# A change to a kernel

A Trainium2 kernel in raw Bass. Each change is traced through the code before it is run; then its result is given, and at the end why.

## The inputs

From the reference program:

~~~python
kernel_name = 'mk_decoder_preln_d1_seqx_r8_83f4bb'
~~~

The reference program's inputs, by name, type and shape:

~~~text
x: float32 [64, 64, 128]
ctx_768: float32 [64, 64, 96]
L0_attn_key: float32 [4, 256, 128]
L0_attn_value: float32 [4, 256, 128]
L0_attn_in_proj_weight: float32 [384, 128]
L0_attn_out_proj_weight: float32 [128, 128]
L0_xattn_Wq: float32 [128, 128]
L0_xattn_bq: float32 [128]
L0_xattn_Wk: float32 [96, 128]
L0_xattn_bk: float32 [128]
L0_xattn_Wv: float32 [96, 128]
L0_xattn_bv: float32 [128]
L0_xattn_W1: float32 [128, 256]
L0_xattn_b1: float32 [256]
L0_xattn_W2: float32 [256, 128]
L0_xattn_b2: float32 [128]
L0_ffn_wq: float32 [128, 128]
L0_ffn_wk: float32 [128, 128]
L0_ffn_wv: float32 [128, 128]
L0_ffn_wo: float32 [128, 128]
L0_ffn_w_router: float32 [128, 8]
L0_ffn_wg: float32 [8, 128, 384]
L0_ffn_wu: float32 [8, 128, 384]
L0_ffn_wd: float32 [8, 384, 128]
L0_ffn_g1: float32 [128]
L0_ffn_g2: float32 [128]
~~~

## The kernel

This version passes the check below. Parts that the changes do not touch are left out, as marked.

~~~python
from contextlib import ExitStack
import numpy as np
import concourse.bass as bass
from concourse import mybir
F32 = mybir.dt.float32
BF16 = mybir.dt.bfloat16
I32 = mybir.dt.int32
ALU = mybir.AluOpType
ACT = mybir.ActivationFunctionType
AX = mybir.AxisListType
P = 128
BATCH, SEQ, E, CE = 64, 64, 128, 96
HEADS, D = 16, 8
TOKENS = BATCH * SEQ
TILE, SUB = 512, 4
TILES = TOKENS // TILE
SUBS = TOKENS // P
EXPERTS, HIDDEN = 8, 384
HC = HIDDEN // P
FF = 256
W_GATE, W_UP, W_DOWN = 0, HIDDEN, 2 * HIDDEN
# ... lines 22 to 33 stand in the diff
SLOTS = 4
GROUPS = HEADS // SLOTS
ROWS = P // GROUPS
# ... lines 37 to 49 stand in the diff
def by_slot(w):
# ... lines 51 to 53 left out
def constants():
# ... lines 55 to 68 left out
    c[:, C_SIN:C_SIN + SEQ] = np.tile(np.repeat(np.sin(emb).T, SLOTS, axis=0), (GROUPS, 1))
    q, k = np.arange(P)[:, None] % SEQ, np.arange(SEQ)[None, :]
# ... lines 71 to 79 stand in the diff
JOBS = sorted(((t, k) for t in range(TILES) for k in range(KINDS)), key=lambda x: 3 * x[0] + 10 * x[1])
N_JOBS = len(JOBS)
TILE_OF, KIND_OF = [t for t, _ in JOBS], [k for _, k in JOBS]
JOB_OF = {x: n for n, x in enumerate(JOBS)}
DISTANCE = 4
assert all(JOB_OF[t, k + 1] - JOB_OF[t, k] >= DISTANCE for t in range(TILES) for k in range(KINDS - 1))
STEPS = {
# ... lines 87 to 92 left out
    -1: {SELF: (((), ()), (("oT",), ("wo",)), ((), ()), ((), ())),
         CROSS: (((), ()), (("oT",), ("h0",)), (("h1",), ()), (("ff",), ())),
# ... lines 95 to 105 stand in the diff
def first_steps():
    for name in ("st", "ap", "xT", "k", "q", "v"):
        yield name, 0
# ... lines 109 to 117 stand in the diff
            following = (n, p + 1) if p < SUB - 1 else (n + 1, 0)
            if following[0] < N_JOBS:
# ... lines 120 to 132 left out
        self.c, self.bank = c, c % BANKS
    def filled(self):
        return self.c + 1
    def drained(self):
        return self.c // BANKS + 1
# ... lines 138 to 153 left out
USES, NORMS = count_uses()
# ... lines 155 to 159 left out
def wait(eng, sem, value):
    if value > 0:
        eng.wait_ge(sem, value)
# ... lines 163 to 165 left out
def _build(nc, ctx, a, out):
    def sb(name, shape, dt=F32):
        return ctx.enter_context(nc.sbuf_tensor(name, shape, dt))
    def sem(name):
        return ctx.enter_context(nc.semaphore(name))
    const = sb("const", [P, C_ALL])
    ident = const[:, C_ID:C_ID + P]
# ... lines 173 to 189 left out
    small = sb("small", [P, 16])
# ... lines 191 to 199 stand in the diff
    rboth = [sb(f"rboth{r}", [P, SUB]) for r in range(2)]
# ... lines 201 to 204 left out
    oT = sb("oT", [P, TILE])
    h1T = sb("h1T", [P, 2, TILE])
    hT = sb("hT", [P, TILE])
    qT = [sb(f"qT{r}", [P, TILE]) for r in range(2)]
    kS = [sb(f"kS{r}", [P, TILE]) for r in range(2)]
    room = [sb(f"room{r}", [P, HEADS * TILE]) for r in range(2)]
    xs = [room[0][:, HALF * TILE + t * TILE:HALF * TILE + (t + 1) * TILE].rearrange("p (s e) -> p s e", s=SUB)
# ... lines 212 to 216 left out
    probsT = [sb(f"probsT{r}", [P, HEADS // 2, P]) for r in range(2)]
# ... lines 218 to 266 stand in the diff
    ps_o, ps_g = ring[0:2]
# ... lines 268 to 272 left out
    pool_const = sem("pool_const")
# ... lines 274 to 285 left out
    ring_filled = sem("ring_filled")
    ring_drained = [sem(f"ring_drained{r}") for r in range(BANKS)]
# ... lines 288 to 291 left out
    normed = sem("normed")
    third_rows = sem("third_rows")
    b2_added = sem("b2_added")
# ... lines 295 to 313 stand in the diff
    xbT_filled, xbT_copied = sem("xbT_filled"), sem("xbT_copied")
    gu_filled, tanh_ready, gated, h_ready = sem("gu_filled"), sem("tanh_ready"), sem("gated"), sem("h_ready")
# ... lines 316 to 430 stand in the diff
    def later(eng, sem_, value):
        if value > 0:
            eng.wait_ge(sem_, value)
    def there(i, c):
        return 0 <= i * UNROLL + c < USED
    g_bank = [banks[:, r, 0:HIDDEN] for r in range(2)]
    u_bank = [banks[:, 2 + r, 0:HIDDEN] for r in range(2)]
# ... lines 438 to 446 stand in the diff
            sl = slice(t * SUBS // PARTS, (t + 1) * SUBS // PARTS)
            for k in range(2):
                y_k = y_dram[k * TOKENS:(k + 1) * TOKENS].rearrange("(p s) e -> p s e", p=P)
                sp.dma_start(y_both[k][:, sl, :], y_k[:, sl, :]).then_inc(y_loaded[t], 16)
        for t in range(TILES):
# ... lines 452 to 494 stand in the diff
        pe.wait_ge(experts_loaded, 16 * (2 + HC))
        def expert(i, c):
            j = i * UNROLL + c
            at = expert_at[0:1, j:j + 1]
# ... lines 499 to 502 left out
        def rows_T(i, c):
# ... lines 504 to 510 stand in the diff
            pe.wait_ge(w_copied, j + 1)
# ... lines 512 to 530 left out
        def step(i, c):
            e = expert(i, c)
            if there(i, c + 3):
                rows_T(i, c + 3)
            if there(i, c + 2):
                gate_up(i, c + 2)
            down(i, c, e)
        blocks(step)
    def experts_act(act):
# ... lines 540 to 547 left out
        def rows_out(i, c):
# ... lines 549 to 551 left out
            nc.scalar.activation(xbT[c % 2], x_bank, ACT.Copy).then_inc(xbT_copied, 1)
        def tanh(i, c):
            j, r = i * UNROLL + c, c % 2
            act.wait_ge(gu_filled, j + 1)
# ... lines 556 to 562 stand in the diff
# ... lines 563 to 567 left out
        def step(i, c):
            if there(i, c + 3):
                rows_out(i, c + 3)
                hold_weights(i, c + 3)
            if there(i, c + 2):
                tanh(i, c + 2)
        blocks(step)
    def experts_dve(dve):
        V = nc.vector
        def gate(i, c):
# ... lines 578 to 582 left out
            V.tensor_tensor(hh[r], th[r], u_bank[r], ALU.mult).then_inc(h_ready, 1)
        def copy_y(i, c):
# ... lines 585 to 591 stand in the diff
            if there(i, c + 2):
# ... lines 593 to 618 stand in the diff
    c_t = a["ctx_768"].rearrange("b q e -> (b q) e").rearrange("(t s p) e -> t p s e", s=SUB, p=P)
    out_t = out.rearrange("b q e -> (b q) e").rearrange("(t s p) e -> t p s e", s=SUB, p=P)
    def column(name, lo=0):
        return a[name][lo:lo + P].rearrange("(p o) -> p o", o=1)
# ... lines 623 to 625 left out
    def _(sp):
# ... lines 627 to 632 left out
        first = [(w_given[:, 0:3, :], a["L0_attn_in_proj_weight"].rearrange("(k p) e -> p k e", p=P)),
                 (const[:], a["const"]), (w_given[:, 3, :], a["L0_attn_out_proj_weight"])]
        assert len(first) == N_FIRST_LOADS
        load_x(0)
        for dst, src in first:
# ... lines 638 to 651 left out
        for dst, src in loads:
            sp.dma_start(dst, src).then_inc(weights_loaded, 16)
        def spread_keys(n):
# ... lines 655 to 659 left out
            if KIND_OF[n] == ROTARY:
                sp.wait_ge(k_rotated, TILE_OF[n] + 1)
            else:
                u = used("k", n)
# ... lines 664 to 675 stand in the diff
            sp.dma_start(w_exp[:, :, W_UP:W_DOWN], a["L0_ffn_wu"].rearrange("x p h -> p x h"))\
# ... lines 677 to 689 left out
        for n in range(N_JOBS):
            if n + 2 < N_JOBS:
# ... lines 692 to 702 stand in the diff
        mm = nc.tensor.matmul
# ... lines 704 to 723 left out
        def transposes(ps_g, src, rows=P):
            for s in range(SUB):
                last = nc.tensor.transpose(ps_g[0:rows, s * P:(s + 1) * P], src[:, s, :], ident)
            return last
# ... lines 728 to 734 left out
        def drained(u):
            pe.wait_ge(ring_drained[u.bank], u.drained())
        def free(u):
            wait(pe, ring_drained[u.bank], u.drained() - 1)
        def use(name, n):
# ... lines 740 to 752 left out
            elif name in ("wo", "h0", "h1"):
                drained(used("oT", n))
            elif name == "ff":
                drained(used("h0", n))
# ... lines 757 to 762 stand in the diff
            if name == "xT":
                last = transposes(ps_g, xh)
            elif name == "cT":
                last = transposes(ps_g, cin[t % 2], CE)
# ... lines 767 to 773 stand in the diff
                    last = mm(ps_g[:, s * P:(s + 1) * P], oT[:, s * P:(s + 1) * P], w, start=True, stop=True)
# ... lines 775 to 782 left out
# ... lines 783 to 788 stand in the diff
                last = values(ps_g, src, w)
# ... lines 790 to 850 left out
# ... lines 851 to 862 stand in the diff
        def exps(n, p):
            pair = n * SUB + p
            if pair >= 2:
                act.wait_ge(ring_filled, used("att", *divmod(pair - 2, SUB)).filled())
# ... lines 867 to 888 left out
# ... lines 889 to 897 stand in the diff
            v = vbd[n % 2][:].rearrange("p (k c) -> p k c", c=2 * (D + 1))
            ps = ring[u.bank][:].rearrange("p (k c) -> p k c", c=D)
            for q in range(2):
                rows = slice(SEQ * q, SEQ * q + SEQ)
                last = nc.scalar.activation(v[rows, :, q * (D + 1):q * (D + 1) + D], ps[rows], ACT.Copy)
            last.then_inc(ring_drained[u.bank], 1)
        def use(name, n):
            kind, r = KIND_OF[n], n % 2
            if name == "ap":
                apply(n)
            elif name == "ap2":
# ... lines 909 to 915 stand in the diff
                values_out(u, n)
                return
            if name == "k":
                wait(act, kbd_loaded[r], 16 * SLOTS * (n // 2))
            act.wait_ge(ring_filled, u.filled())
            ps_g = ring[u.bank]
# ... lines 922 to 947 left out
        first = first_steps()
# ... lines 949 to 963 left out
        nc.scalar.activation(w_turned[:], turned, ACT.Copy).then_inc(setup_drained, 1)
        act.wait_ge(setup_filled, 3)
        nc.scalar.activation(w_f[:, 3:5, :], turned, ACT.Copy).then_inc(setup_drained, 1)
        walk(steps, nothing, nothing, nothing, exps)
# ... lines 968 to 978 stand in the diff
        def shift_scores(n, p):
            pair = n * SUB + p
            dve.wait_ge(scores_ready, pair + 1)
            V.reduce_max(rmax[p % 2][:].rearrange("p (g k) -> p g k", g=GROUPS), ps_s, AX.X).then_inc(rmax_ready, 1)
# ... lines 983 to 1012 left out
        def use(name, n):
            kind, t = KIND_OF[n], TILE_OF[n]
            if name == "st":
                if kind == SELF:
                    dve.wait_ge(x_loaded[t], 16)
                else:
                    u = used("wo" if kind == CROSS else "ff", JOB_OF[t, kind - 1])
                    dve.wait_ge(ring_drained[u.bank], u.drained())
                stats_of(NORMS["st", n], xs[t])
            elif name == "st2":
# ... lines 1023 to 1029 stand in the diff
                elif name == "wo" and kind == ROTARY:
                    wait(dve, base_ready, t)
# ... lines 1032 to 1037 left out
                ps_g = ring[u.bank]
                drained = ring_drained[u.bank]
                by_sub = ps_g[:].rearrange("p (s e) -> p s e", s=SUB)
                if name == "ff" or name == "wo" and kind == SELF:
# ... lines 1042 to 1050 stand in the diff
                     .then_inc(drained, 1)
# ... lines 1052 to 1056 left out
        first = first_steps()
        for name, n in first:
            use(name, n)
            if name == "ap":
# ... lines 1061 to 1068 stand in the diff
        V.tensor_copy(in_slots(w_xqk[0:CE, 1, :]), by_slot(w_x[0:CE, 1, :]))
        V.tensor_copy(in_slots(ident_slots[:]), by_slot(ident))
        for k in range(2):
            V.tensor_scalar(in_slots(w_f[:, k, :]), by_slot(w_given_f[:, k, :]), cols[:, 5:6], None, ALU.mult)
# ... lines 1073 to 1082 stand in the diff
    def _(pool):
        G = nc.gpsimd
# ... lines 1085 to 1091 left out
        def step(out_, x, y, op, last=None):
            wait(pool, pool_step, count[0])
            ins = G.tensor_tensor(out_, x, y, op)
            ins.then_inc(pool_step, 1)
            count[0] = count[0] + 1
            if last is not None:
                pool.wait_ge(pool_step, count[0])
                pool.sem_inc(last, 1)
# ... lines 1100 to 1127 left out
        def use(name, n):
# ... lines 1129 to 1133 left out
            elif name == "ap" and kind == CROSS:
                pool.wait_ge(normed, NORMS["st", n])
# ... lines 1136 to 1143 stand in the diff
                if name == "kr":
                    wait(pool, kbd_loaded[r], 16 * SLOTS * (n // 2))
                    G.tensor_tensor(kS[r][:], rope[:, 2, :], rope[:, 3, :], ALU.add).then_inc(k_rotated, 1)
# ... lines 1147 to 1151 left out
        first = first_steps()
# ... lines 1153 to 1160 left out
        for r in range(2):
            v = vbd[r][:].rearrange("p (k c) -> p k c", c=2 * (D + 1))
            for q in range(2):
                rows = slice(SEQ * q, SEQ * q + SEQ)
                last = G.memset(v[rows, :, q * (D + 1) + D:q * (D + 1) + D + 1], 1.0)
        last.then_inc(pool_const, 1)
        pool.wait_ge(pool_const, 1)
        G.memset(kbd[0][:, SLOTS // 2:, :], 0.0).then_inc(keys_cleared[0], 1)
# ... lines 1169 to 1176 stand in the diff
          "L0_xattn_W1", "L0_xattn_b1", "L0_xattn_W2", "L0_xattn_b2",
# ... lines 1178 to 1193 left out
~~~

## The check

Each version is built for the chip and then run in the instruction-level simulator with its race detector on. The run must end, and the outputs must be finite and agree with the reference within bounds. A version can fail by a data race, a semaphore race, a deadlock, NaN or inf, wrong values, a read of memory that it has not written, or a refusal by the build. The simulator fills memory that was never written with NaN and refuses most reads of bytes that still belong to an earlier tile. The race detector takes semaphore waits and drains, with what follows from them, as order. Queue order serves between TensorE's matmuls and transposes, except in the row-tile case below; on another engine it does not order a compute instruction's write after an earlier compute instruction's read, whatever the distance. It also counts as data races, when nothing orders them, two engines on one PSUM bank and 32-partition quadrant, reads included; two matmuls from different row tiles of one tiling mode into one bank and quadrant; and two Pool instructions in which different Q7 cores both read or both write the same 16 partitions, the cores being counted from each operand's start partition. A wait on an engine's compute instruction covers its earlier compute instructions. Most reads of SBUF or PSUM bytes last written under another tensor's name are refused, padding included.

## Change 1, to the kernel above

~~~diff
--- before.py
+++ after.py
@@ -22,12 +22,11 @@
 W_ALL = W_DOWN + HC * E
 USED = (2 * TOKENS + EXPERTS * (P - 1)) // P
 BLOCKS = USED + 1
-CHOICES = 2 * SUBS
-CHUNK = 16
 UNROLL = 8
+DUMMIES = USED - 2 * TOKENS // P
+REGION = TOKENS // P + 1
+ROW = E + 2
 HELD = 4
-TURNS = BLOCKS // UNROLL
-assert BLOCKS == TURNS * UNROLL
 SCALE = float(D) ** -0.5
 VW = HEADS * (D + 1)
 HALF = HEADS // 2
@@ -37,13 +36,11 @@
 QUARTER = P // 4
 BANKS = 4
 C_ID, C_ROT, C_LOW, C_COS, C_SIN, C_MASK, C_IOTA, C_BLK = 0, 128, 256, 384, 448, 512, 576, 584
-C_COL = C_BLK + BLOCKS
-C_SPARE = C_COL + 1
-C_WIDE = C_SPARE + BLOCKS
-C_HEAD = C_WIDE + P
-C_ALL = C_HEAD
+C_ROW = C_BLK + BLOCKS
+C_PAD = C_ROW + 2 * SUBS
+C_ALL = C_PAD + EXPERTS + DUMMIES
 N_FIRST_LOADS, N_LOADS = 3, 18
-EXPORT = 2 * 16
+MOVED = 2 * SUB * 16
 def slot_row(c):
     h, d = divmod(c, D)
     return h // SLOTS * ROWS + d * SLOTS + h % SLOTS
@@ -71,9 +68,10 @@
     c[:, C_MASK:C_MASK + SEQ] = np.where(k > q, -1e30, 0.0)
     c[:, C_IOTA:C_IOTA + EXPERTS] = np.arange(EXPERTS)
     c[:, C_BLK:C_BLK + BLOCKS] = np.arange(BLOCKS)
-    c[:, C_COL] = np.arange(P)
-    c[:, C_SPARE:C_SPARE + BLOCKS] = 2 * TOKENS + P * np.arange(BLOCKS)[None, :] + np.arange(P)[:, None]
-    c[:, C_WIDE:C_WIDE + P] = np.arange(P)
+    p, sub = np.arange(P)[:, None], np.arange(SUBS)[None, :]
+    for k in range(2):
+        c[:, C_ROW + k * SUBS:C_ROW + (k + 1) * SUBS] = k * TOKENS + p * SUBS + sub
+    c[:, C_PAD:C_PAD + EXPERTS + DUMMIES] = 2 * TOKENS + P * np.arange(EXPERTS + DUMMIES)[None, :] + p
     return c
 SELF, CROSS, ROTARY = range(3)
 KINDS = 3
@@ -95,11 +93,15 @@
          ROTARY: (((), ()), (("oT",), ("wo", "st2")), ((), ("ap2",)), ((), ("hT",)))},
     -2: {SELF: (((), ()), ((), ()), ((), ()), ((), ())),
          CROSS: (((), ()), ((), ()), ((), ()), ((), ())),
-         ROTARY: (((), ("lg",)), ((), ()), ((), ()), ((), ()))},
+         ROTARY: (((), ("lg",)), ((), ("rk",)), ((), ("s0",)), ((), ("s1",)))},
+    -3: {SELF: (((), ()), ((), ()), ((), ()), ((), ())),
+         CROSS: (((), ()), ((), ()), ((), ()), ((), ())),
+         ROTARY: (((), ()), ((), ("s2", "s3")), ((), ()), ((), ()))},
 }
-NOT_ON_PE = ("st", "ap", "ap3", "st2", "ap2")
+MOVES = ("s0", "s1", "s2", "s3")
+NOT_ON_PE = ("st", "ap", "ap3", "st2", "ap2") + MOVES
 def steps_at(n, p, place):
-    for away in (-2, -1, 1, 2):
+    for away in (-3, -2, -1, 1, 2):
         if 0 <= n + away < N_JOBS:
             for name in STEPS[away][KIND_OF[n + away]][p][place]:
                 yield name, n + away
@@ -109,9 +111,19 @@
     for name in ("st", "ap", "xT", "k"):
         yield name, 1
 def last_steps():
-    yield "lg", N_JOBS - 2
-    for name in ("oT", "wo", "st2", "ap2", "hT", "lg"):
-        yield name, N_JOBS - 1
+    last = N_JOBS - 1
+    yield "lg", last - 1
+    yield "s2", last - 2
+    yield "s3", last - 2
+    yield "oT", last
+    yield "wo", last
+    yield "rk", last - 1
+    yield "st2", last
+    yield "ap2", last
+    for name in MOVES:
+        yield name, last - 1
+    for name in ("hT", "lg", "rk") + MOVES:
+        yield name, last
 def walk(steps, scores, shift, attend, exps):
     for n in range(N_JOBS):
         for p in range(SUB):
@@ -191,9 +203,9 @@
     fres = [sb(f"fres{r}", [P, SUB, E]) for r in range(4)]
     cin = [sb(f"cin{r}", [P, SUB, CE]) for r in range(2)]
     xh = sb("xh", [P, SUB, E])
-    hn = sb("hn", [P, SUB, E])
+    moved = [sb(f"moved{r}", [P, 2, SUB, ROW]) for r in range(2)]
+    hn = [moved[r][:, 0, :, 0:E] for r in range(2)]
     hres = sb("hres", [P, SUB, E])
-    base = sb("base", [P, SUB, E])
     stats = sb("stats", [P, SUB, 6])
     mv = [sb(f"mv{r}", [P, SUB, 2]) for r in range(2)]
     rstd = [sb(f"rstd{r}", [P, SUB]) for r in range(2)]
@@ -218,49 +230,45 @@
     rmax = [sb(f"rmax{r}", [P, HEADS]) for r in range(2)]
     rden = [sb(f"rden{r}", [P, HEADS]) for r in range(2)]
     att = [sb(f"att{r}", [P, SUB, E]) for r in range(2)]
-    lg_all = sb("lg_all", [P, SUBS, EXPERTS])
     ones = sb("ones", [P, P])
-    wide_b = sb("wide_b", [P, P], BF16)
     warm = sb("warm", [P, 1])
-    big = EXPERTS * SUBS
-    spare, route = room[0][:], room[1][:]
-    def grid(k):
-        return route[:, k * big:(k + 1) * big].rearrange("p (s e) -> p s e", e=EXPERTS)
-    oh0, oh1, sel3, less, keyed, second, scan0, scan1, rank = [grid(k) for k in range(9)]
-    sel = route[:, 2 * big:3 * big]
-    line = [route[:, 9 * big + k * SUBS:9 * big + (k + 1) * SUBS] for k in range(9)]
-    top0, top1, idx0, idx1, gap, w1st, wsum = line[:7]
-    weight0, weight1 = sb("weight0", [P, SUBS]), sb("weight1", [P, SUBS])
-    pos_f = sb("pos_f", [P, CHOICES])
-    pos_i = sb("pos_i", [P, 3, CHOICES], I32)
-    row_f, blk_f = sb("row_f", [P, CHOICES]), sb("blk_f", [P, CHOICES])
-    found = sb("found", [P, 7, BLOCKS])
-    gather_rows = sb("gather_rows", [P, BLOCKS], I32)
-    scatter_rows = sb("scatter_rows", [P, BLOCKS], I32)
-    counts_i = sb("counts_i", [P, EXPERTS], I32)
-    blocks_i = sb("blocks_i", [P, EXPERTS], I32)
-    blocks_f = sb("blocks_f", [P, 3, EXPERTS])
-    first_row = sb("first_row", [P, EXPERTS])
+    logits = sb("logits", [P, SUB, EXPERTS])
+    top = sb("top", [P, 2, SUB])
+    first_at = sb("first_at", [P, 2, SUB])
+    less, keyed, second = [sb(name, [P, SUB, EXPERTS]) for name in ("less", "keyed", "second")]
+    chosen = sb("chosen", [P, 2, SUB, EXPERTS])
+    sel = sb("sel", [P, SUB, EXPERTS])
+    carried = sb("carried", [P, SUB + 1, EXPERTS])
+    at_expert = sb("at_expert", [P, 2, SUB, EXPERTS])
+    pos_f = sb("pos_f", [P, 2, SUB])
+    pos_i = [sb(f"pos_i{r}", [P, 2, SUB], I32) for r in range(2)]
+    gap, w1st, wsum = [sb(name, [P, SUB]) for name in ("gap", "w1st", "wsum")]
+    region_at = sb("region_at", [P, EXPERTS])
+    last_row = sb("last_row", [P, EXPERTS])
+    pad_at = sb("pad_at", [1, EXPERTS], I32)
+    counts_i = sb("counts_i", [1, EXPERTS], I32)
+    blocks_i = sb("blocks_i", [1, EXPERTS], I32)
+    blocks_f = sb("blocks_f", [1, 4, EXPERTS])
     expert_at = sb("expert_at", [1, BLOCKS], I32)
-    past = route[0:1, 12 * big:12 * big + BLOCKS * EXPERTS].rearrange("p (j e) -> p j e", e=EXPERTS)
-    past_sum = route[0:1, 15 * big:15 * big + BLOCKS]
+    base_at = sb("base_at", [1, BLOCKS], I32)
+    past = sb("past", [1, 2, BLOCKS, EXPERTS])
+    past_sum = sb("past_sum", [1, 3, BLOCKS])
+    pads = room[0][:, SLOTS * TILE:SLOTS * TILE + (EXPERTS + DUMMIES) * ROW].rearrange("p (k c) -> p k c", c=ROW)
+    spare = room[1][:]
     def spare_pair(at, n):
         return [spare[:, at + r * n:at + (r + 1) * n] for r in range(2)]
-    xb = [spare[:, r * P:(r + 1) * P] for r in range(UNROLL)]
-    yb = [spare[:, (UNROLL + r) * P:(UNROLL + r + 1) * P] for r in range(UNROLL)]
-    xbT = spare_pair(2 * UNROLL * P, P)
-    th, hh = [spare_pair(2 * (UNROLL + 1) * P + 2 * k * HIDDEN, HIDDEN) for k in range(2)]
-    held_at = 2 * (UNROLL + 1) * P + 4 * HIDDEN
+    xb = [spare[:, r * ROW:(r + 1) * ROW] for r in range(UNROLL)]
+    yb_at = UNROLL * ROW
+    yb = [spare[:, yb_at + r * P:yb_at + (r + 1) * P] for r in range(UNROLL)]
+    xbT_at = yb_at + UNROLL * P
+    xbT = spare_pair(xbT_at, P)
+    th, hh = [spare_pair(xbT_at + 2 * P + 2 * k * HIDDEN, HIDDEN) for k in range(2)]
+    held_at = xbT_at + 2 * P + 4 * HIDDEN
     w_held = [spare[:, held_at + r * W_DOWN:held_at + (r + 1) * W_DOWN] for r in range(HELD)]
     y_both = [spare[:, k * SUBS * E:(k + 1) * SUBS * E].rearrange("p (s e) -> p s e", e=E) for k in range(2)]
-    residual = route[:, 16 * big:].rearrange("p (s e) -> p s e", e=E)
-    row_hot = route[:, 16 * big:].bitcast(BF16).rearrange("p (m r) -> p m r", r=P)
-    half_blk = CHOICES * BLOCKS // 2
-    blk_hot = spare[:, 0:half_blk].bitcast(BF16).rearrange("p (m j) -> p m j", j=BLOCKS)
-    blk_code = spare[:, half_blk:3 * half_blk].bitcast(BF16).rearrange("p (m t j) -> p m t j", t=2, j=BLOCKS)
-    hn_dram = nc.dram_tensor("hn_dram", [P, SUBS, E], F32).ap()
-    base_dram = nc.dram_tensor("base_dram", [P, SUBS, E], F32).ap()
-    y_dram = nc.dram_tensor("y_dram", [2 * TOKENS + BLOCKS * P, E], F32).ap()
+    residual = room[0][:, HALF * TILE:].rearrange("p (s e) -> p s e", e=E)
+    moved_dram = nc.dram_tensor("moved_dram", [(EXPERTS * REGION + DUMMIES) * P, ROW], F32).ap()
+    y_dram = nc.dram_tensor("y_dram", [2 * TOKENS + (EXPERTS + DUMMIES) * P, E], F32).ap()
     banks = ctx.enter_context(nc.psum_tensor("ps_s", [P, GROUPS, 512], F32))
     ps_s = banks[:, :, 0:SLOTS * SEQ].rearrange("p g (k s) -> p g k s", k=SLOTS)
     ring = [ctx.enter_context(nc.psum_tensor(f"ring{r}", [P, 512], F32)) for r in range(BANKS)]
@@ -295,19 +303,18 @@
     q_rotated = sem("q_rotated")
     k_rotated = sem("k_rotated")
     base_ready = sem("base_ready")
-    exported = sem("exported")
     dve_chain = sem("dve_chain")
     sel_ready = sem("sel_ready")
-    ranks_ready = sem("ranks_ready")
     gap_ready = sem("gap_ready")
     weight_ready = sem("weight_ready")
+    doubled = sem("doubled")
+    rows_known = sem("rows_known")
+    rows_moved = sem("rows_moved")
+    pads_zero = sem("pads_zero")
+    pads_ready = sem("pads_ready")
+    pads_known = sem("pads_known")
+    pads_stored = sem("pads_stored")
     experts_known = sem("experts_known")
-    rows_known = sem("rows_known")
-    blocks_hot = [sem(f"blocks_hot{c}") for c in range(CHOICES // CHUNK)]
-    rows_hot = sem("rows_hot")
-    coded = sem("coded")
-    inverted = sem("inverted")
-    addresses_ready = sem("addresses_ready")
     gate_up_ready = sem("gate_up_ready")
     xb_loaded = [sem(f"xb_loaded{r}") for r in range(UNROLL)]
     y_stored = [sem(f"y_stored{r}") for r in range(UNROLL)]
@@ -316,115 +323,91 @@
     w_copied = sem("w_copied")
     y_filled, y_copied = sem("y_filled"), sem("y_copied")
     PARTS = 8
-    base_loaded = sem("base_loaded")
     y_loaded = [sem(f"y_loaded{t}") for t in range(PARTS)]
-    weights_known = sem("weights_known")
-    weighed = sem("weighed")
     first_added = sem("first_added")
     summed = sem("summed")
     stored = sem("stored")
     def used(*key):
         return USES[key]
-    def route_dve(dve):
+    chain = [0]
+    def in_turn(dve, ins):
+        chain[0] += 1
+        ins.then_inc(dve_chain, 1)
+        dve.wait_ge(dve_chain, chain[0])
+    def choose_dve(dve, n):
+        V, t, u = nc.vector, TILE_OF[n], used("lg", n)
+        iota = const[:, C_IOTA:C_IOTA + EXPERTS].unsqueeze(1).broadcast_to([P, SUB, EXPERTS])
+        def wide(x):
+            return x.unsqueeze(2).broadcast_to([P, SUB, EXPERTS])
+        dve.wait_ge(ring_filled, u.filled())
+        V.tensor_copy(logits[:], ring[u.bank][:, 0:SUB * EXPERTS].rearrange("p (s e) -> p s e", s=SUB))\
+         .then_inc(ring_drained[u.bank], 1)
+        dve.wait_ge(ring_drained[u.bank], u.drained())
+        for k, src in enumerate((logits, second)):
+            in_turn(dve, V.reduce_max(top[:, k, :], src[:], AX.X))
+            in_turn(dve, V.tensor_tensor(less[:], src[:], wide(top[:, k, :]), ALU.is_lt))
+            in_turn(dve, V.scalar_tensor_tensor(keyed[:], less[:], float(EXPERTS), iota, ALU.mult, ALU.add))
+            in_turn(dve, V.tensor_reduce(first_at[:, k, :], keyed[:], AX.X, ALU.min))
+            in_turn(dve, V.tensor_tensor(chosen[:, k], iota, wide(first_at[:, k, :]), ALU.is_equal))
+            if k == 0:
+                in_turn(dve, V.scalar_tensor_tensor(second[:], chosen[:, 0], -1e30, logits[:], ALU.mult, ALU.add))
+        wait(dve, weight_ready, t)
+        V.tensor_tensor(gap[:], top[:, 1, :], top[:, 0, :], ALU.subtract).then_inc(gap_ready, 1)
+        V.tensor_copy(carried[:, 0, :], region_at[:] if t == 0 else carried[:, SUB, :])
+        in_turn(dve, V.tensor_tensor(sel[:], chosen[:, 0], chosen[:, 1], ALU.add))
+        for s in range(SUB):
+            add = V.tensor_tensor(carried[:, s + 1, :], carried[:, s, :], sel[:, s, :], ALU.add)
+            if s < SUB - 1:
+                in_turn(dve, add)
+            else:
+                add.then_inc(sel_ready, 1)
+    def place_dve(dve, n):
+        V, t, u = nc.vector, TILE_OF[n], used("rk", n)
+        dve.wait_ge(ring_filled, u.filled())
+        rank = ring[u.bank][:, 0:SUB * EXPERTS].rearrange("p (s e) -> p s e", s=SUB)
+        if t == TILES - 1:
+            in_turn(dve, V.tensor_copy(last_row[:], ring[u.bank][:, SUB * EXPERTS:(SUB + 1) * EXPERTS]))
+        V.tensor_tensor(at_expert[:], chosen[:], rank.unsqueeze(1).broadcast_to([P, 2, SUB, EXPERTS]), ALU.mult)\
+         .then_inc(ring_drained[u.bank], 1)
+        dve.wait_ge(ring_drained[u.bank], u.drained())
+        in_turn(dve, V.reduce_sum(pos_f[:], at_expert[:], AX.X))
+        r = t % 2
+        wait(dve, rows_moved, MOVED * (t - 1))
+        V.tensor_copy(pos_i[r][:], pos_f[:])
+        rows = const[:, C_ROW:C_ROW + 2 * SUBS].rearrange("p (k s) -> p k s", k=2)[:, :, t * SUB:(t + 1) * SUB]
+        V.tensor_copy(moved[r][:].bitcast(I32)[:, :, :, E], rows)
+        dve.wait_ge(weight_ready, t + 1)
+        in_turn(dve, V.tensor_scalar(wsum[:], w1st[:], 2.0, 2.0, ALU.mult, ALU.add))
+        in_turn(dve, V.reciprocal(moved[r][:, 0, :, E + 1], wsum[:]))
+        V.tensor_tensor(moved[r][:, 1, :, E + 1], w1st[:], moved[r][:, 0, :, E + 1], ALU.mult).then_inc(rows_known, 1)
+    def tables_dve(dve):
         V = nc.vector
-        n = [0]
-        def step(ins):
-            n[0] += 1
-            ins.then_inc(dve_chain, 1)
-            dve.wait_ge(dve_chain, n[0])
-        iota = const[:, C_IOTA:C_IOTA + EXPERTS].unsqueeze(1).broadcast_to([P, SUBS, EXPERTS])
-        def wide(x):
-            return x.unsqueeze(2).broadcast_to([P, SUBS, EXPERTS])
-        for src, top, idx, oh in ((lg_all[:], top0, idx0, oh0), (second, top1, idx1, oh1)):
-            step(V.reduce_max(top, src, AX.X))
-            step(V.tensor_tensor(less, src, wide(top), ALU.is_lt))
-            step(V.scalar_tensor_tensor(keyed, less, float(EXPERTS), iota, ALU.mult, ALU.add))
-            step(V.tensor_reduce(idx, keyed, AX.X, ALU.min))
-            step(V.tensor_tensor(oh, iota, wide(idx), ALU.is_equal))
-            if src is not second:
-                step(V.scalar_tensor_tensor(second, oh, -1e30, src, ALU.mult, ALU.add))
-        V.tensor_tensor(sel3, oh0, oh1, ALU.add).then_inc(sel_ready, 1)
-        V.tensor_tensor(gap, top1, top0, ALU.subtract).then_inc(gap_ready, 1)
-        dve.wait_ge(ranks_ready, 1)
-        within = ps_g[:, 0:big].rearrange("p (s e) -> p s e", e=EXPERTS)
-        total = ps_g[:, big:2 * big].rearrange("p (s e) -> p s e", e=EXPERTS)
-        step(V.tensor_copy(scan0, total))
-        src, dst = scan0, scan1
-        for k in (1, 2, 4, 8, 16):
-            V.tensor_copy(dst[:, 0:k, :], src[:, 0:k, :])
-            step(V.tensor_tensor(dst[:, k:, :], src[:, k:, :], src[:, 0:SUBS - k, :], ALU.add))
-            src, dst = dst, src
-        step(V.tensor_scalar(counts_i[:], src[:, SUBS - 1, :], float(P - 1), None, ALU.add))
-        step(V.tensor_scalar(blocks_i[:], counts_i[:], 7, None, ALU.logical_shift_right))
-        step(V.tensor_copy(blocks_f[:, 0, :], blocks_i[:]))
-        a0, b0 = 0, 1
+        V.tensor_copy(pad_at[:], last_row[0:1, :]).then_inc(pads_known, 1)
+        in_turn(dve, V.tensor_scalar(counts_i[:], last_row[0:1, :], float(P - 1), None, ALU.add))
+        in_turn(dve, V.tensor_scalar(blocks_i[:], counts_i[:], 7, None, ALU.logical_shift_right))
+        in_turn(dve, V.tensor_copy(blocks_f[:, 3, :], blocks_i[:]))
+        first = const[0:1, C_IOTA:C_IOTA + EXPERTS]
+        in_turn(dve, V.scalar_tensor_tensor(blocks_f[:, 3, :], first, -float(REGION), blocks_f[:, 3, :],
+                                            ALU.mult, ALU.add))
+        a0, b0 = 3, 0
         for k in (1, 2, 4):
             V.tensor_copy(blocks_f[:, b0, 0:k], blocks_f[:, a0, 0:k])
-            step(V.tensor_tensor(blocks_f[:, b0, k:], blocks_f[:, a0, k:], blocks_f[:, a0, 0:EXPERTS - k], ALU.add))
-            a0, b0 = b0, (2 if k == 1 else a0)
+            in_turn(dve, V.tensor_tensor(blocks_f[:, b0, k:], blocks_f[:, a0, k:], blocks_f[:, a0, 0:EXPERTS - k],
+                                         ALU.add))
+            a0, b0 = b0, 1 - b0
         ends = blocks_f[:, a0, :]
-        step(V.tensor_copy(blocks_f[:, b0, :], blocks_i[:]))
-        step(V.tensor_tensor(first_row[:], ends, blocks_f[:, b0, :], ALU.subtract))
-        step(V.tensor_scalar(first_row[:], first_row[:], float(P), None, ALU.mult))
-        step(V.tensor_tensor(rank, src, total, ALU.subtract))
-        step(V.tensor_tensor(rank, rank, within, ALU.add))
-        step(V.tensor_tensor(rank, rank, first_row[:].unsqueeze(1).broadcast_to([P, SUBS, EXPERTS]), ALU.add))
-        for k, oh in enumerate((oh0, oh1)):
-            step(V.tensor_tensor(keyed, oh, rank, ALU.mult))
-            step(V.reduce_sum(pos_f[:, k * SUBS:(k + 1) * SUBS], keyed, AX.X))
-        step(V.tensor_copy(pos_i[:, 0, :], pos_f[:]))
-        step(V.tensor_scalar(pos_i[:, 1, :], pos_i[:, 0, :], 7, None, ALU.logical_shift_right))
-        step(V.tensor_scalar(pos_i[:, 2, :], pos_i[:, 0, :], P - 1, None, ALU.bitwise_and))
-        step(V.tensor_copy(blk_f[:], pos_i[:, 1, :]))
-        V.tensor_copy(row_f[:], pos_i[:, 2, :]).then_inc(rows_known, 1)
-        dve.wait_ge(rows_known, 1)
-        for c in range(CHOICES // CHUNK):
-            ms = range(c * CHUNK, (c + 1) * CHUNK)
-            if c < CHOICES // CHUNK // 2:
-                for m in ms:
-                    last = V.tensor_scalar(blk_hot[:, m, :], wide_b[:, 0:BLOCKS], blk_f[:, m:m + 1], None, ALU.is_equal)
-                last.then_inc(blocks_hot[c], 1)
-            for m in ms:
-                V.tensor_scalar(row_hot[:, m, :], wide_b[:], row_f[:, m:m + 1], None, ALU.is_equal)
-            dve.wait_ge(blocks_hot[c], 1)
-            V.tensor_scalar(blk_code[:, ms[0]:ms[-1] + 1, 0, :], blk_hot[:, ms[0]:ms[-1] + 1, :],
-                            const[:, C_COL:C_COL + 1], None, ALU.mult).then_inc(rows_hot, 1)
-        step(V.tensor_tensor(past, const[0:1, C_BLK:C_BLK + BLOCKS].unsqueeze(2).broadcast_to([1, BLOCKS, EXPERTS]),
-                             ends[0:1, :].unsqueeze(1).broadcast_to([1, BLOCKS, EXPERTS]), ALU.is_ge))
-        step(V.reduce_sum(past_sum, past, AX.X))
-        V.tensor_scalar(expert_at[:], past_sum, float(EXPERTS - 1), float(W_ALL), ALU.min, ALU.mult)\
-         .then_inc(experts_known, 1)
-        dve.wait_ge(inverted, 1)
-        partition, code = ps_o[:, 0:BLOCKS], ps_o[:, BLOCKS:2 * BLOCKS]
-        unused, second_choice, subtile, sub_f, gather_f, target, extra = [found[:, k, :] for k in range(7)]
-        V.tensor_scalar(unused, code, 0.0, None, ALU.is_equal)
-        V.tensor_scalar(second_choice, code, float(SUBS), None, ALU.is_gt)
-        step(V.tensor_scalar(subtile, code, -1.0, 0.0, ALU.add, ALU.max))
-        V.tensor_tensor(extra, unused, const[:, C_SPARE:C_SPARE + BLOCKS], ALU.mult)
-        step(V.scalar_tensor_tensor(sub_f, second_choice, -float(SUBS), subtile, ALU.mult, ALU.add))
-        step(V.scalar_tensor_tensor(gather_f, partition, float(SUBS), sub_f, ALU.mult, ALU.add))
-        V.tensor_copy(gather_rows[:], gather_f).then_inc(addresses_ready, 1)
-        step(V.scalar_tensor_tensor(target, second_choice, float(TOKENS), gather_f, ALU.mult, ALU.add))
-        V.tensor_tensor(scatter_rows[:], target, extra, ALU.add).then_inc(addresses_ready, 1)
-        dve.wait_ge(weight_ready, 1)
-        step(V.tensor_scalar(wsum, w1st, 1.0, None, ALU.add))
-        step(V.reciprocal(weight0[:], wsum))
-        V.tensor_tensor(weight1[:], w1st, weight0[:], ALU.mult).then_inc(weights_known, 1)
-    def invert_act(act):
-        for c in range(CHOICES // CHUNK):
-            act.wait_ge(blocks_hot[c], 1)
-            for m in range(c * CHUNK, (c + 1) * CHUNK):
-                last = nc.scalar.activation(blk_code[:, m, 1, :], blk_hot[:, m, :], ACT.Copy, scale=float(m + 1))
-            last.then_inc(coded, 1)
-    def invert_pe(pe):
-        for c in range(CHOICES // CHUNK):
-            pe.wait_ge(rows_hot, c + 1)
-            pe.wait_ge(coded, c + 1)
-            for m in range(c * CHUNK, (c + 1) * CHUNK):
-                last = nc.tensor.matmul(ps_o[:, 0:2 * BLOCKS], row_hot[:, m, :],
-                                        blk_code[:, m].rearrange("p t j -> p (t j)"),
-                                        start=(m == 0), stop=(m == CHOICES - 1))
-        last.then_inc(inverted, 1)
+        in_turn(dve, V.tensor_scalar(blocks_f[:, 2, :], blocks_f[:, 3, :], -1.0, float(REGION), ALU.mult, ALU.add))
+        block = const[0:1, C_BLK:C_BLK + BLOCKS]
+        def wide(x):
+            return x.unsqueeze(1).broadcast_to([1, BLOCKS, EXPERTS])
+        in_turn(dve, V.tensor_tensor(past[:, 0], block.unsqueeze(2).broadcast_to([1, BLOCKS, EXPERTS]), wide(ends),
+                                     ALU.is_ge))
+        V.reduce_sum(past_sum[:, 0], past[:, 0], AX.X)
+        in_turn(dve, V.tensor_tensor(past[:, 1], past[:, 0], wide(blocks_f[:, 2, :]), ALU.mult))
+        in_turn(dve, V.reduce_sum(past_sum[:, 1], past[:, 1], AX.X))
+        V.tensor_scalar(expert_at[:], past_sum[:, 0], float(EXPERTS - 1), float(W_ALL), ALU.min, ALU.mult)
+        in_turn(dve, V.tensor_tensor(past_sum[:, 2], past_sum[:, 1], block, ALU.add))
+        V.tensor_scalar(base_at[:], past_sum[:, 2], float(P), None, ALU.mult).then_inc(experts_known, 1)
     def blocks(step):
         for j in range(USED):
             step(*divmod(j, UNROLL))
@@ -438,9 +421,19 @@
     x_bank = ps_o[:, 0:P]
     y_bank = [ring[2 + r][:, 0:E] for r in range(2)]
     def experts_sp(sp):
-        sp.wait_ge(exported, EXPORT * TILES)
-        sp.wait_ge(inverted, 1)
-        sp.dma_start(residual, base_dram).then_inc(base_loaded, 16)
+        sp.wait_ge(pads_known, 1)
+        for e in range(EXPERTS):
+            at = sp.value_load(pad_at[0:1, e:e + 1], min_val=0, max_val=(EXPERTS * REGION - 1) * P)
+            sp.dma_start(moved_dram[bass.ds(at, P), :], pads[:, e, :]).then_inc(pads_stored, 16)
+        sp.wait_ge(experts_known, 1)
+        sp.wait_ge(rows_moved, MOVED * TILES)
+        sp.wait_ge(pads_stored, 16 * (EXPERTS + DUMMIES))
+        for j in range(USED):
+            r = j % UNROLL
+            if j >= UNROLL:
+                sp.wait_ge(y_stored[r], 16 * (j // UNROLL))
+            at = sp.value_load(base_at[0:1, j:j + 1], min_val=0, max_val=(EXPERTS * REGION + DUMMIES - 1) * P)
+            sp.dma_start(xb[r], moved_dram[bass.ds(at, P), :]).then_inc(xb_loaded[r], 16)
         for r in range(UNROLL):
             sp.wait_ge(y_stored[r], 16 * ((USED - r + UNROLL - 1) // UNROLL))
         for t in range(PARTS):
@@ -452,43 +445,14 @@
             sp.wait_ge(summed, t + 1)
             sp.dma_start(out_t[t], residual[:, t * SUB:(t + 1) * SUB, :]).then_inc(stored, 16)
         sp.wait_ge(stored, 16 * TILES)
-    def invert_pool(pool):
-        pool.wait_ge(rows_known, 1)
-        for c in range(CHOICES // CHUNK // 2, CHOICES // CHUNK):
-            for m in range(c * CHUNK, (c + 1) * CHUNK):
-                last = nc.gpsimd.tensor_scalar(blk_hot[:, m, :], wide_b[:, 0:BLOCKS], blk_f[:, m:m + 1], None,
-                                               ALU.is_equal)
-            last.then_inc(blocks_hot[c], 1)
     def experts_pool(pool):
         G = nc.gpsimd
-        hn_rows = hn_dram.rearrange("p s e -> (p s) e")
-        def column(table, i, c):
-            j = i * UNROLL + c
-            return table[:, j:j + 1]
-        def gather(i, c):
-            r = c % UNROLL
-            G.indirect_dma_start(out=xb[r], out_offset=None, in_=hn_rows,
-                                 in_offset=bass.IndirectOffsetOnAxis(ap=column(gather_rows, i, c), axis=0))\
-             .then_inc(xb_loaded[r], 16)
-        def scatter(i, c):
-            r = c % UNROLL
+        for j in range(USED):
+            r = j % UNROLL
+            pool.wait_ge(y_copied, j + 1)
             G.indirect_dma_start(out=y_dram, in_=yb[r], in_offset=None,
-                                 out_offset=bass.IndirectOffsetOnAxis(ap=column(scatter_rows, i, c), axis=0))\
-            .then_inc(y_stored[r], 16)
-        pool.wait_ge(exported, EXPORT * TILES)
-        pool.wait_ge(addresses_ready, 2)
-        for c in range(UNROLL):
-            gather(0, c)
-        for j in range(USED):
-            i, c = divmod(j, UNROLL)
-            if there(i, c + UNROLL):
-                pool.wait_ge(xbT_filled, j + 1)
-                gather(i, c + UNROLL)
-            if there(i, c - 1):
-                pool.wait_ge(y_copied, j)
-                scatter(i, c - 1)
-        pool.wait_ge(y_copied, USED)
-        scatter(*divmod(USED - 1, UNROLL))
+                                 out_offset=bass.IndirectOffsetOnAxis(ap=xb[r].bitcast(I32)[:, E:E + 1], axis=0))\
+             .then_inc(y_stored[r], 16)
     def experts_pe(pe):
         mm = nc.tensor.matmul
         pe.wait_ge(experts_known, 1)
@@ -504,7 +468,7 @@
             r = c % UNROLL
             pe.wait_ge(xb_loaded[r], (i + c // UNROLL) * 16 + 16)
             later(pe, xbT_copied, i * UNROLL + c)
-            nc.tensor.transpose(x_bank, xb[r], ident).then_inc(xbT_filled, 1)
+            nc.tensor.transpose(x_bank, xb[r][:, 0:E], ident).then_inc(xbT_filled, 1)
         def gate_up(i, c):
             j, r = i * UNROLL + c, c % 2
             pe.wait_ge(xbT_copied, j + 1)
@@ -556,7 +520,6 @@
             later(act, h_ready, j - 1)
             nc.scalar.activation(th[r], g_bank[r], ACT.Tanh, scale=0.5).then_inc(tanh_ready, 1)
         act.wait_ge(experts_known, 1)
-        act.wait_ge(inverted, 1)
         act.wait_ge(gate_up_ready, 1)
         for c in range(3):
             hold_weights(0, c)
@@ -585,7 +548,7 @@
             r = c % UNROLL
             dve.wait_ge(y_filled, i * UNROLL + c + 1)
             later(dve, y_stored[r], (i + c // UNROLL) * 16)
-            V.tensor_scalar(yb[r], y_bank[c % 2], 0.5, None, ALU.mult).then_inc(y_copied, 1)
+            V.tensor_scalar(yb[r], y_bank[c % 2], xb[r][:, E + 1:E + 2], None, ALU.mult).then_inc(y_copied, 1)
         gate(0, 0)
         gate(0, 1)
         def step(i, c):
@@ -593,26 +556,15 @@
                 gate(i, c + 2)
             copy_y(i, c)
         blocks(step)
-    def weigh_act(act):
-        y1 = y_both[1]
-        act.wait_ge(weights_known, 1)
-        for s in range(SUBS):
-            if s % (SUBS // PARTS) == 0:
-                act.wait_ge(y_loaded[s // (SUBS // PARTS)], 32)
-            nc.scalar.activation(y1[:, s, :], y1[:, s, :], ACT.Copy, scale=weight1[:, s:s + 1]).then_inc(weighed, 1)
     def combine_dve(dve):
         V = nc.vector
-        dve.wait_ge(base_loaded, 16)
+        dve.wait_ge(base_ready, TILES)
         y0, y1 = y_both
         for t in range(TILES):
-            for s in range(t * SUB, (t + 1) * SUB):
-                if s % (SUBS // PARTS) == 0:
-                    dve.wait_ge(y_loaded[s // (SUBS // PARTS)], 32)
-                V.scalar_tensor_tensor(y0[:, s, :], y0[:, s, :], weight0[:, s:s + 1], residual[:, s, :],
-                                       ALU.mult, ALU.add).then_inc(first_added, 1)
-            dve.wait_ge(weighed, (t + 1) * SUB)
-            dve.wait_ge(first_added, (t + 1) * SUB)
             sl = slice(t * SUB, (t + 1) * SUB)
+            dve.wait_ge(y_loaded[t], 32)
+            V.tensor_tensor(y0[:, sl, :], y0[:, sl, :], residual[:, sl, :], ALU.add).then_inc(first_added, 1)
+            dve.wait_ge(first_added, t + 1)
             V.tensor_tensor(residual[:, sl, :], y0[:, sl, :], y1[:, sl, :], ALU.add).then_inc(summed, 1)
     block = ctx.enter_context(nc.Block())
     x_t = a["x"].rearrange("b q e -> (b q) e").rearrange("(t s p) e -> t p s e", s=SUB, p=P)
@@ -664,12 +616,11 @@
                 sp.wait_ge(ring_drained[u.bank], u.drained())
             for k in range(SLOTS):
                 sp.dma_start(kbd[r][k:P:SLOTS, k, :], kS[r][k:P:SLOTS, :]).then_inc(kbd_loaded[r], 16)
-        def export(t):
-            sl = slice(t * SUB, t * SUB + SUB)
-            sp.wait_ge(normed, NORMS["st2", JOB_OF[t, ROTARY]])
-            sp.dma_start(hn_dram[:, sl, :], hn[:]).then_inc(exported, 16)
-            sp.wait_ge(base_ready, t + 1)
-            sp.dma_start(base_dram[:, sl, :], base[:]).then_inc(exported, 16)
+        def store_dummies():
+            sp.wait_ge(pads_ready, 1)
+            for k in range(DUMMIES):
+                rows = (EXPERTS * REGION + k) * P
+                sp.dma_start(moved_dram[rows:rows + P, :], pads[:, EXPERTS + k, :]).then_inc(pads_stored, 16)
         def load_experts():
             sp.dma_start(w_exp[:, :, W_GATE:W_UP], a["L0_ffn_wg"].rearrange("x p h -> p x h"))\
               .then_inc(experts_loaded, 16)
@@ -692,11 +643,9 @@
                 spread_keys(n + 2)
             if n == 1:
                 load_experts()
-            if n > 0 and KIND_OF[n - 1] == ROTARY:
-                export(TILE_OF[n - 1])
+                store_dummies()
             if n + 3 < N_JOBS and KIND_OF[n + 3] == CROSS and TILE_OF[n + 3] >= 2:
                 load_ctx(TILE_OF[n + 3])
-        export(TILES - 1)
         experts_sp(sp)
     @block.tensor
     def _(pe):
@@ -757,6 +706,9 @@
                 drained(used("h1", n))
             elif name == "lg":
                 drained(used("hT", n))
+            elif name == "rk":
+                pe.wait_ge(sel_ready, t + 1)
+                pe.wait_ge(pool_const, 2)
             else:
                 drained(used("cT" if kind == CROSS and name != "q" else "xT", n))
             free(u)
@@ -767,7 +719,7 @@
             elif name == "oT":
                 last = transposes(ps_g, att[r])
             elif name == "hT":
-                last = transposes(ps_g, hn)
+                last = transposes(ps_g, hn[t % 2])
             elif name == "wo":
                 w = w_a[:, 3, :] if kind == SELF else w_f[:, 5, :]
                 for s in range(SUB):
@@ -783,6 +735,13 @@
             elif name == "lg":
                 for s in range(SUB):
                     last = mm(ps_g[:, s * EXPERTS:(s + 1) * EXPERTS], hT[:, s * P:(s + 1) * P], w_r[:],
+                              start=True, stop=True)
+            elif name == "rk":
+                rank = ps_g[:, 0:SUB * EXPERTS].rearrange("p (s e) -> p s e", s=SUB)
+                mm(rank, const[:, C_LOW:C_LOW + P], sel[:], start=True, stop=False)
+                last = mm(rank, ones[:], carried[:, 0:SUB, :], start=False, stop=True)
+                if t == TILES - 1:
+                    last = mm(ps_g[:, SUB * EXPERTS:(SUB + 1) * EXPERTS], ones[:], carried[:, SUB, :],
                               start=True, stop=True)
             elif name == "v":
                 src, w = {SELF: (xT, w_a[:, 2, :]), CROSS: (cT, w_x[0:CE, 2, :]), ROTARY: (xT, w_f[:, 2, :])}[kind]
@@ -851,12 +810,8 @@
         setup_rotated()
         scores(0, 0)
         walk(steps, scores, nothing, attend, transpose_scores)
-        pe.wait_ge(sel_ready, 1)
         for r in range(BANKS):
             pe.wait_ge(ring_drained[r], (N_USES - r + BANKS - 1) // BANKS)
-        mm(ps_g[:, 0:SUBS * EXPERTS], const[:, C_LOW:C_LOW + P], sel[:], start=True, stop=True)
-        mm(ps_g[:, 256:512], ones[:], sel[:], start=True, stop=True).then_inc(ranks_ready, 1)
-        invert_pe(pe)
         experts_pe(pe)
     @block.scalar
     def _(act):
@@ -889,9 +844,9 @@
         def apply_rms(n):
             m, t = NORMS["st2", n], TILE_OF[n]
             act.wait_ge(factors_ready, m)
-            wait(act, exported, EXPORT * t)
+            wait(act, rows_moved, MOVED * (t - 1))
             for s in range(SUB):
-                last = nc.scalar.activation(hn[:, s, :], hres[:, s, :], ACT.Copy, scale=rstd[m % 2][:, s:s + 1])
+                last = nc.scalar.activation(hn[t % 2][:, s, :], hres[:, s, :], ACT.Copy, scale=rstd[m % 2][:, s:s + 1])
             last.then_inc(normed, 1)
         def values_out(u, n):
             act.wait_ge(ring_filled, u.filled())
@@ -909,7 +864,10 @@
                 apply_rms(n)
             elif name == "ap3":
                 apply_third(n)
-            if name in ("st", "ap", "ap3", "st2", "ap2", "wo", "ff", "lg", "qr", "kr") or (kind == ROTARY and name in ("q", "k")):
+            elif name == "rk":
+                act.wait_ge(gap_ready, TILE_OF[n] + 1)
+                nc.scalar.activation(w1st[:], gap[:], ACT.Exp).then_inc(weight_ready, 1)
+            if name in MOVES or name in ("st", "ap", "ap3", "st2", "ap2", "wo", "ff", "lg", "rk", "qr", "kr") or (kind == ROTARY and name in ("q", "k")):
                 return
             u = used(name, n)
             if name == "v":
@@ -968,11 +926,7 @@
         act.wait_ge(experts_loaded, 16 * (2 + HC))
         nc.scalar.activation(w_exp[:, :, 0:W_DOWN], w_exp[:, :, 0:W_DOWN], ACT.Copy, scale=cols[:, 6:7])\
           .then_inc(gate_up_ready, 1)
-        act.wait_ge(gap_ready, 1)
-        nc.scalar.activation(w1st[:], gap[:], ACT.Exp).then_inc(weight_ready, 1)
-        invert_act(act)
         experts_act(act)
-        weigh_act(act)
     @block.vector
     def _(dve):
         V = nc.vector
@@ -1023,7 +977,11 @@
                 u = used("wo", n)
                 dve.wait_ge(ring_drained[u.bank], u.drained())
                 stats_of(NORMS["st2", n], hres)
-            elif name in ("wo", "ff", "lg", "qr", "kr") or (kind == ROTARY and name in ("q", "k")):
+            elif name == "lg":
+                choose_dve(dve, n)
+            elif name == "rk":
+                place_dve(dve, n)
+            elif name in ("wo", "ff", "qr", "kr") or (kind == ROTARY and name in ("q", "k")):
                 u = used(name, n)
                 if name == "ff":
                     dve.wait_ge(b2_added, t + 1)
@@ -1042,9 +1000,6 @@
                     V.tensor_tensor(xs[t], by_sub, xs[t], ALU.add).then_inc(drained, 1)
                 elif name == "wo":
                     V.tensor_tensor(hres[:], by_sub, fres[t % 4][:], ALU.add).then_inc(drained, 1)
-                elif name == "lg":
-                    V.tensor_copy(lg_all[:, t * SUB:t * SUB + SUB, :],
-                                  ps_g[:, 0:SUB * EXPERTS].rearrange("p (s e) -> p s e", s=SUB)).then_inc(drained, 1)
                 else:
                     k = ("q", "qr", "k", "kr").index(name)
                     V.tensor_tensor(by_seq(rope[:, k, :]), by_seq(ps_g[:]), table(C_SIN if k % 2 else C_COS), ALU.mult)\
@@ -1061,8 +1016,8 @@
                 break
         dve.wait_ge(first_loaded, 16 * N_FIRST_LOADS)
         V.tensor_copy(identb[:], ident)
-        V.tensor_copy(wide_b[:], const[:, C_WIDE:C_WIDE + P])
         V.tensor_copy(maskb[:], const[:, C_MASK:C_MASK + SEQ]).then_inc(casts_ready, 1)
+        V.tensor_scalar(region_at[:], const[:, C_IOTA:C_IOTA + EXPERTS], float(REGION), None, ALU.mult)
         steps(first)
         dve.wait_ge(weights_loaded, 16 * N_LOADS)
         V.tensor_copy(in_slots(w_xqk[:, 0, :]), by_slot(w_x[:, 0, :]))
@@ -1073,10 +1028,10 @@
         V.tensor_scalar(w_f[:, 2, :], w_f[:, 2, :], cols[:, 5:6], None, ALU.mult)
         V.tensor_scalar(w_r[:], w_r[:], cols[:, 6:7], None, ALU.mult).then_inc(const_ready, 1)
         shift_scores(0, 0)
+        dve.wait_ge(pads_zero, 1)
+        V.tensor_copy(pads.bitcast(I32)[:, :, E], const[:, C_PAD:C_PAD + EXPERTS + DUMMIES]).then_inc(pads_ready, 1)
         walk(steps, nothing, shift_scores, normalise, nothing)
-        u = used("lg", N_JOBS - 1)
-        dve.wait_ge(ring_drained[u.bank], u.drained())
-        route_dve(dve)
+        tables_dve(dve)
         experts_dve(dve)
         combine_dve(dve)
     @block.gpsimd
@@ -1136,8 +1091,18 @@
                 G.tensor_tensor(xs[t], xs[t], b2[:].unsqueeze(1).broadcast_to([P, SUB, E]),
                                 ALU.add).then_inc(b2_added, 1)
             elif name == "ap2":
-                wait(pool, exported, EXPORT * t)
-                G.tensor_tensor(base[:], hres[:], xs[t], ALU.add).then_inc(base_ready, 1)
+                G.tensor_tensor(xs[t], hres[:], xs[t], ALU.add).then_inc(base_ready, 1)
+                pool.wait_ge(normed, NORMS["st2", n])
+                wait(pool, rows_moved, MOVED * (t - 1))
+                G.tensor_copy(moved[t % 2][:, 1, :, 0:E], hn[t % 2]).then_inc(doubled, 1)
+            elif name in MOVES:
+                s = MOVES.index(name)
+                pool.wait_ge(rows_known, t + 1)
+                pool.wait_ge(doubled, t + 1)
+                for k in range(2):
+                    G.indirect_dma_start(out=moved_dram, in_=moved[t % 2][:, k, s, :], in_offset=None,
+                                         out_offset=bass.IndirectOffsetOnAxis(ap=pos_i[t % 2][:, k, s:s + 1], axis=0))\
+                     .then_inc(rows_moved, 16)
             elif name in ("qr", "kr"):
                 u = used(name, n)
                 pool.wait_ge(ring_drained[u.bank], u.drained())
@@ -1169,8 +1134,8 @@
         steps(first)
         G.memset(kbd[1], 0.0).then_inc(keys_cleared[1], 1)
         G.memset(ones[:], 1.0).then_inc(pool_const, 1)
+        G.memset(pads, 0.0).then_inc(pads_zero, 1)
         walk(steps, nothing, nothing, nothing, nothing)
-        invert_pool(pool)
         experts_pool(pool)
 INPUTS = ["x", "ctx_768", "L0_attn_in_proj_weight", "L0_attn_out_proj_weight",
           "L0_xattn_Wq", "L0_xattn_bq", "L0_xattn_Wk", "L0_xattn_bk", "L0_xattn_Wv", "L0_xattn_bv",
~~~

### Trace

1. The hunks in order.
   - Constants: CHOICES and TURNS go; DUMMIES, REGION=33, ROW=130 and MOVED=128 come; const gains C_ROW and C_PAD columns.
   - Schedule: `rk` and moves `s0..s3` at offsets -2 and -3; `last_steps` is extended.
   - Buffers: `hn` becomes a view of `moved[r]`, two slots; `base` goes; small routing tensors are added; `pads` sits in room[0], `spare` in room[1]; `moved_dram` is new.
   - Semaphores: `exported` and the inversion ones go; `doubled`, `rows_moved`, `pads_*` come.
   - `choose_dve`, `place_dve` and `tables_dve` replace `route_dve`.
   - SP, Pool, PE, ACT and DVE expert and combine code follow.
   - SP stores dummies; PE gets `rk`; ACT gets the Exp per tile; Pool gets the doubled copy and the scatters.

2. Sizes. USED = (8192+1016)//128 = 71, DUMMIES = 7. `pads` takes 15*130 = 1950 columns from 2048, to 3998, below the `xs` start at 4096. In `spare`: xb 1040, yb to 2064, xbT to 2320, th and hh to 3856, w_held to 6928, inside 8192. `y_both` fills 8192 exactly and is loaded after all `y_stored` waits. What else uses room[0] columns 2048 to 3998 is in lines left out.

3. Do the row numbers come out right? `region_at` is 33e on every partition; `mm(rank, ones[:], carried[:, 0:SUB, :]...)` sums 128 partitions, giving 4224e plus earlier counts, and C_LOW adds the rank within the subtile. For tile 7 the extra matmul gives region start plus total. Largest pad start: 7*4224+4096 = 33664 = 263*128, the `max_val`; 128 more rows end the region. These bounds agree.

4. Does the block table hold? `blocks_f[3]` is 33e+ceil(count/128), less 33e. The scan goes 3→0, 0→1, 1→0 and leaves row 3 intact. `past_sum[:, 1]` adds 33-nb for each finished expert, so block j starts at 33e+(j-blocks before e). Past the last expert it is 264+(j-total); total is at least 64, so at most 270, the last dummy. Rows read are all written by moves, pads or dummies.

5. Do the single DVE buffers get overwritten early? `sel` and `carried` are read by PE in `rk`; the next `lg` comes after it on PE, and `choose_dve` waits for that `ring_filled`. `gap` has `wait(dve, weight_ready, t)`. `w1st` is read in `place_dve`; ACT's next write waits for `gap_ready`, a later DVE instruction. `carried[:, SUB]` is read after `ring_filled` of `rk`, which followed `sel_ready`. All ordered.

6. Operands: `at_expert` takes one PSUM input, Pool touches only SBUF, offsets are [P,1] I32. `ones` is read after `pe.wait_ge(pool_const, 2)`. `region_at` precedes `const_ready` on DVE, and scores follow it. No refusal shows.

7. `xs[t]` is now updated in place in `ap2`. Combine waits `base_ready` 8, and the output is written over the same room[0] columns. The Pool wait that makes `hres` available is not printed beside this branch; the operand `hres` was read there already, and `apply_rms` waits `factors_ready`. Nothing printed breaks it.

8. Now `moved[t % 2]` and `rows_moved`. Each tile's eight scatters add 16 each to one semaphore, 128 per tile. Reuse of a slot at tile t needs tiles 0..t-2 finished: 128*(t-1). ACT has `wait(act, rows_moved, MOVED * (t - 1))`, Pool the same in `ap2`, DVE the same in `place_dve`. The count is right in total. Question: can scatters of tile t-1 be in flight then, and feed the same count?

9. Run the late rotary jobs, consecutive in JOBS (keys 32, 35, 38, 41). For tiles 4 to 7 call the jobs a..a+3. At job a+3, p=1, Pool issues `s2`, `s3` of job a (tile 4). At p=2, `steps_at` takes away=-2 before -1: Pool issues `s0` of job a+1 (tile 5), then handles `ap2` of job a+2 (tile 6). That `ap2` waits 128*5 = 640, meant for tiles 0..4, after the two tile 5 scatters are issued with 32 further counts. ACT waits for 640 beside the same traffic.
   Early rotary jobs, further apart, are worse: all eight moves of tile t-1 precede `ap2` of t.

10. Is tile t-1 gated on tile t-2 landing? `s0` waits `rows_known` and `doubled` of t-1; those waits in turn required only 128*(t-2), tiles 0..t-3. Pool waits for no scatter between `s3` of t-2 and `s0` of t-1. Hence scatters of t-2 and t-1 may be outstanding together.

11. Does the shared queue give an order? The Trainium skill's DMA page says a DMA's 16 engines finish independently, that two DMAs in flight sharing one semaphore let a wait pass before the earlier has landed, and asks for one semaphore per in-flight slot. It says also that DMAs through one queue are not ordered in completion. So 640 can be met with, say, 32 counts from tile 5 while 32 of tile 4 are missing. ACT would then write `hn[0]` while a tile 4 scatter still reads `moved[0]`. The data hazard follows from the ambiguous wait.

12. Two other shared counts: `pads_stored` is waited only at its full 16*15 = 240, and `stored` at its full total. `y_stored[r]` and `xb_loaded[r]` are per slot, and slot r is refilled only after `y_stored[r]` reached its value. Those close.

13. Deadlock: `last_steps` places `s2`, `s3` of last-2 before `ap2` of last, so 128*6 is reachable; `pads_zero` depends on Pool's early steps. None is seen.

14. Weighing: arithmetic, sizes and order of steps hold. The fault is the `rows_moved` wait on partial counts with two tiles' scatters in flight, on ACT, Pool and DVE alike, present from the first tiles that reuse a slot. A semaphore race is the forecast, ahead of the data race on `moved` that it would cause.

Verdict before the run: it fails with a semaphore race (chance of passing: 27 in 100).

### Result

The version failed with a semaphore race.

~~~text
SemaphoreRace: Activation (I-12544) waits for semaphore $149 rows_moved >= 128, which can be met by Pool (I-17026) (incremented it to 16), Pool (I-17029) (incremented it to 32), Pool (I-17034) (incremented it to 48), Pool (I-17037) (incremented it to 64), Pool (I-17064) (incremented it to 80), Pool (I-17067) (incremented it to 96), Pool (I-17072) (incremented it to 112), Pool (I-17075) (incremented it to 128) and also by Pool (I-17137) (incremented it to 144), Pool (I-17140) (incremented it to 160), Pool (I-17148) (incremented it to 176), Pool (I-17151) (incremented it to 192), Pool (I-17172) (incremented it to 208), Pool (I-17175) (incremented it to 224), Pool (I-17180) (incremented it to 240), Pool (I-17183) (incremented it to 256): on hardware the wait may pass after either.
~~~

## Trying a fix

Steps 8 to 11 found this. `rows_moved >= 128` is Activation's wait in `apply_rms` at t=2: Pool's increments to 16..128 are tile 0's scatters, those to 144..256 tile 1's. A semaphore per `moved` slot separates the counts; Pool, DVE and SP waits need it too.

~~~diff
--- before.py
+++ after.py
@@ -310,5 +310,5 @@
     doubled = sem("doubled")
     rows_known = sem("rows_known")
-    rows_moved = sem("rows_moved")
+    rows_moved = [sem(f"rows_moved{r}") for r in range(2)]
     pads_zero = sem("pads_zero")
     pads_ready = sem("pads_ready")
@@ -373,5 +373,5 @@
         in_turn(dve, V.reduce_sum(pos_f[:], at_expert[:], AX.X))
         r = t % 2
-        wait(dve, rows_moved, MOVED * (t - 1))
+        wait(dve, rows_moved[r], MOVED * (t // 2))
         V.tensor_copy(pos_i[r][:], pos_f[:])
         rows = const[:, C_ROW:C_ROW + 2 * SUBS].rearrange("p (k s) -> p k s", k=2)[:, :, t * SUB:(t + 1) * SUB]
@@ -427,5 +427,6 @@
             sp.dma_start(moved_dram[bass.ds(at, P), :], pads[:, e, :]).then_inc(pads_stored, 16)
         sp.wait_ge(experts_known, 1)
-        sp.wait_ge(rows_moved, MOVED * TILES)
+        for r in range(2):
+            sp.wait_ge(rows_moved[r], MOVED * (TILES // 2))
         sp.wait_ge(pads_stored, 16 * (EXPERTS + DUMMIES))
         for j in range(USED):
@@ -845,5 +846,5 @@
             m, t = NORMS["st2", n], TILE_OF[n]
             act.wait_ge(factors_ready, m)
-            wait(act, rows_moved, MOVED * (t - 1))
+            wait(act, rows_moved[t % 2], MOVED * (t // 2))
             for s in range(SUB):
                 last = nc.scalar.activation(hn[t % 2][:, s, :], hres[:, s, :], ACT.Copy, scale=rstd[m % 2][:, s:s + 1])
@@ -1094,5 +1095,5 @@
                 G.tensor_tensor(xs[t], hres[:], xs[t], ALU.add).then_inc(base_ready, 1)
                 pool.wait_ge(normed, NORMS["st2", n])
-                wait(pool, rows_moved, MOVED * (t - 1))
+                wait(pool, rows_moved[t % 2], MOVED * (t // 2))
                 G.tensor_copy(moved[t % 2][:, 1, :, 0:E], hn[t % 2]).then_inc(doubled, 1)
             elif name in MOVES:
@@ -1103,5 +1104,5 @@
                     G.indirect_dma_start(out=moved_dram, in_=moved[t % 2][:, k, s, :], in_offset=None,
                                          out_offset=bass.IndirectOffsetOnAxis(ap=pos_i[t % 2][:, k, s:s + 1], axis=0))\
-                     .then_inc(rows_moved, 16)
+                     .then_inc(rows_moved[t % 2], 16)
             elif name in ("qr", "kr"):
                 u = used(name, n)
~~~

Before tile t, a slot has received t // 2 tiles of 128 counts. Its next scatters follow `rows_known` and `doubled`, hence the DVE, Pool and, through `normed`, ACT waits, so no uncounted increment can meet them. SP waits for 512 on each slot. One more semaphore is used. Every awaited scatter is issued earlier on Pool, so no deadlock is expected. The main risk is a hidden fault in `pads` or the expert phase, whose room sharing rests partly on left-out lines. Chance of passing: 77 in 100.

The patched version passed the check.

The run passed with `rows_moved` split by slot, so the first fault is gone and no second one shows; the patched version was not run on a chip. The patch cures the fault. Scatters of adjacent tiles can still be in flight together, so the double buffering stays, at the price of one more semaphore. The forecast's worry about `pads` and room sharing rested partly on left-out lines, and the check found nothing there.

## Why change 1 failed

The deciding rule is in the Trainium skill's DMA page: two DMAs in flight that share one semaphore can pass a wait before the earlier has landed, so each in-flight slot needs its own. Before the change `wait(act, exported, EXPORT * t)` asked for every export issued so far, and tile t's exports followed `normed` and `base_ready`; no later DMA could fill the count.

A chip would be harmed by the page's rule: `apply_rms` could overwrite `hn[0]` while a scatter still reads `moved[0]`.

The trace in hindsight. The forecast before the run was right, for the right cause. Steps 8 to 11 decided it; step 9's remark that "all eight moves of tile t-1 precede `ap2` of t" for early tiles is what the message shows.

Step 10 is right that the gates of tile t-1's scatters ask for `MOVED * (t - 2)`, which is tiles 0..t-3. It is false in "Pool waits for no scatter between `s3` of t-2 and `s0` of t-1". For t-1 = 2, 3 and 4 the `ap2` of tile t-1 lies between and waits on `rows_moved`, though only for tiles 0..t-3, so the conclusion stands there. For t-1 = 6 the `ap2` of tile 7 lies between and waits for 768 before any scatter of tile 6 is issued, so tiles 5 and 6 are not outstanding together.

Steps 2 and 7 rested partly on left-out lines: other uses of room[0], and the wait that makes `hres` available on Pool. The patched version keeps those lines, so the check found no fault there.

To carry over. When a change double-buffers the source of DMAs, check whether the next slot's DMAs can be in flight while a wait for the earlier slot is pending on the same semaphore; a right total does not identify which DMA landed.
